# A change to a kernel

A Trainium2 kernel in raw Bass. Each change is traced through the code before it is run; then its result is given, and at the end why.

## The inputs

From the reference program:

~~~python
kernel_name = 'mk_audio_tower_d1_tok_audfeat512_r4_8bbcc0'
~~~

The reference program's inputs, by name, type and shape:

~~~text
x: float32 [8, 750, 128]
L0_tok_WQ: float32 [3, 128, 128]
L0_tok_WK: float32 [3, 128, 128]
L0_tok_WV: float32 [3, 128, 128]
L0_tok_BQ: float32 [128]
L0_tok_BK: float32 [128]
L0_tok_BV: float32 [128]
L0_attn_expand: float32 [128, 544]
L0_attn_project: float32 [256, 128]
L0_attn_position_bias_mult: float32 []
L0_ffn_router_w: float32 [64, 128]
L0_ffn_w1: float32 [512, 128]
L0_ffn_b1: float32 [512]
L0_ffn_w2: float32 [128, 512]
L0_ffn_b2: float32 [128]
~~~

## The kernel

This version passes the check below. Parts that the changes do not touch are left out, as marked.

~~~python
from contextlib import ExitStack
import concourse.bass as bass
from concourse import mybir
F32 = mybir.dt.float32
BF16 = mybir.dt.bfloat16
U32 = mybir.dt.uint32
ALU = mybir.AluOpType
ACT = mybir.ActivationFunctionType
AX = mybir.AxisListType
P = 128
B, LX = 8, 750
TAPS = 3
L = LX - TAPS + 1
NT = -(-L // P)
LP = NT * P
REST = L - (NT - 1) * P
HALF = L // 2
NH, DH = 8, 16
GH = 4
NG = NH // GH
KS = 6 * DH
# ... lines 22 to 28 stand in the diff
QUARTERS = 2 * NG
QT = NT // 2
QL = QT * P
QW = (QL, L - QL)
Q_PART = (0, 0, 0, 1, 1, 2)
K_PART = (0, 1, 2, 0, 1, 0)
def rows(t):
    return P if t < NT - 1 else REST
def plain_wait(eng, sem, value):
    eng.wait_ge(sem, value)
def token_attention(nc, ctx, hall, ahead, x, wq, wk, wv, bq, bk, bv):
    def sb(name, shape, dt):
        return ctx.enter_context(nc.sbuf_tensor(name, shape, dt))
    def psum(name, shape, dt):
        return ctx.enter_context(nc.psum_tensor(name, shape, dt))
    def sem(name):
        return ctx.enter_context(nc.semaphore(name))
    w_sb = {n: sb("w_" + n, [P, TAPS, P], F32) for n in "qkv"}
    b_col = {n: sb("b_" + n, [P, 1], F32) for n in "qk"}
    bv_row = sb("bv_row", [P, P], F32)
    ident = sb("ident", [P, P], F32)
    ident_bf = sb("ident_bf", [P, P], BF16)
    warm = sb("warm", [P, 1], F32)
    warm_in = sb("warm_in", [P, 512], BF16)
    xT = sb("xT", [P, 2, LX + 2], F32)
    qk_z = sb("qk_z", [P, 2, L], F32)
    qk_e = sb("qk_e", [P, 2, L], F32)
    parts = {n: sb("parts_" + n, [P, 3, LP], BF16) for n in "qk"}
    q_rep = sb("q_rep", [KM, 2, 2, NH, QL], BF16)
    k_rep = sb("k_rep", [KM, 2, NH, LP], BF16)
    v_z = sb("v_z", [P, NT * P], F32)
    v_e = sb("v_e", [P, NT * P], F32)
    v_hat = sb("v_hat", [P, 2, NT * NH, 32], F32)
    probs = sb("probs", [P, RING, QL], F32)
    out_T = sb("out_T", [P, NG, LP], F32)
    inv_sum = sb("inv_sum", [P, 2, 4 * GH], F32)
    neg_max = sb("neg_max", [P, 2, NH * NT], F32)
    neg_both = sb("neg_both", [P, GH * QT], F32)
    max_parts = sb("max_parts", [P, P], BF16)
    max_T = sb("max_T", [2 * GH * QT, P], BF16)
    ps_a = psum("ps_a", [P, 6, 512], F32)
    ps_pv = psum("ps_pv", [P, 512], F32)
    ps_misc = psum("ps_misc", [P, 512], F32)
    warm_set = sem("a_warm_set")
    loaded = {n: sem("a_loaded_" + n) for n in "qkv"}
    ident_steps = sem("a_ident_steps")
    ident_set = sem("a_ident_set")
    ones_set = sem("a_ones_set")
    v_padded = sem("a_v_padded")
    padded = sem("a_padded")
    x_loaded = [sem(f"a_x_loaded{u}") for u in range(2)]
    p_exp = sem("p_exp")
    p_neg = sem("p_neg")
    p_hi = sem("p_hi")
    p_res = sem("p_res")
    p_mid = sem("p_mid")
    p_split = sem("p_split")
    conv_full = sem("a_conv_full")
    z_copied = sem("a_z_copied")
    z_exped = sem("a_z_exped")
    z_negd = sem("a_z_negd")
    qk_elu = sem("a_qk_elu")
    part_1 = sem("a_part_1")
    qk_resid = sem("a_qk_resid")
    part_2 = sem("a_part_2")
    qk_split = sem("a_qk_split")
    v_ready = sem("a_v_ready")
    q_rep_done = [sem(f"a_q_rep_done{u}") for u in range(2)]
    k_rep_done = [sem(f"a_k_rep_done{g}") for g in range(NG)]
    sc_full = sem("b_sc_full")
    sc_max = sem("b_sc_max")
    mx_both = sem("b_mx_both")
    mx_hi = sem("b_mx_hi")
    mx_split = sem("b_mx_split")
    mx_turned = sem("b_mx_turned")
    mx_copied = sem("b_mx_copied")
    mx_rows = sem("b_mx_rows")
    st_full = sem("c_st_full")
    p_ready = sem("c_p_ready")
    pv_done = sem("c_pv_done")
    pv_copied = sem("c_pv_copied")
    o_turned = sem("c_o_turned")
    o_inv = sem("c_o_inv")
    o_done = sem("c_o_done")
    block = ctx.enter_context(nc.Block())
    PADDED = 6
    def passed(n, which):
        return 4 * n - 2 + ("q", "k", "v0", "v1").index(which) + 1
    def bank_of(n, i):
        if n == 0:
            return ps_a[:, i, :] if i < 5 else ps_pv
        return ps_a[:, 5, :] if (n, i) == (1, 1) else ps_misc
    REP = TERMS * 16
    def replicate_q(eng, n, u, t):
        eng.dma_start(q_rep[DH * t:DH * (t + 1), n % 2, u, :, :],
                      parts["q"][:, Q_PART[t], QL * u:QL * (u + 1)]).then_inc(q_rep_done[u], 16)
    def replicate_k(eng, n, g, t):
        eng.dma_start(k_rep[DH * t:DH * (t + 1), n % 2, GH * g:GH * (g + 1), :],
                      parts["k"][GH * DH * g:GH * DH * (g + 1), K_PART[t], :]).then_inc(k_rep_done[g], 16)
    def probs_step(it, s):
        cb, cs = (it, s - LAG) if s >= LAG else (it - 1, s + STEPS - LAG)
        return (cb, cs) if 0 <= cb < B else None
    def turns(it):
        return (13, 14, 16, 17) if it < B else (1, 2, LAG + 2, LAG + 3)
    def pair_slot(n):
        return ps_a[:, n // 2 % 3 * 2:n // 2 % 3 * 2 + 2, :]
    @block.sync
    def _(sp):
        def load_x(n):
            sp.dma_start(xT[:, n % 2, 0:LX], x[n, :, :]).then_inc(x_loaded[n % 2], 16)
        def load_w(n, w):
            sp.dma_start(w_sb[n][:, :, :], w).then_inc(loaded[n], 16)
        load_w("q", wq)
        load_x(0)
        sp.dma_start(b_col["q"][:, :], bq.rearrange("(c o) -> c o", o=1)).then_inc(loaded["q"], 16)
        ahead["load_mult"](sp)
        load_w("k", wk)
        sp.dma_start(b_col["k"][:, :], bk.rearrange("(c o) -> c o", o=1)).then_inc(loaded["k"], 16)
        load_w("v", wv)
        sp.dma_start(bv_row[:, :], bass.AP(tensor=bv.tensor, offset=0, ap=[[0, P], [1, P]])).then_inc(loaded["v"], 16)
        load_x(1)
        sp.wait_ge(padded, PADDED)
        for t, j in sorted(enumerate(Q_PART), key=lambda tj: tj[1]):
            sp.wait_ge((p_hi, p_mid, p_split)[j], 2)
            replicate_q(sp, 0, 0, t)
        for t in range(TERMS):
            replicate_q(sp, 0, 1, t)
        sp.wait_ge(p_split, 4)
        for t in range(TERMS):
            replicate_k(sp, 0, 1, t)
        def replicate_all_q(n):
            sp.wait_ge(qk_split, 2 * (n - 1) + 1)
            for u in range(2):
                if n > 1:
                    sp.wait_ge(p_ready, (n - 2) * 96 + 72 + 24 * u)
                for t in range(TERMS):
                    replicate_q(sp, n, u, t)
        def replicate_all_k(n):
            sp.wait_ge(qk_split, 2 * (n - 1) + 2)
            for g in range(NG):
                for t in range(TERMS):
                    replicate_k(sp, n, g, t)
        def maxima_rows(mb, k):
            g, u = k // 2, k % 2
            sp.wait_ge(mx_copied, mb * QUARTERS + k + 1)
            sp.dma_start(q_rep[KS:KM, mb % 2, u, GH * g:GH * g + GH, :], max_T[:, :]).then_inc(mx_rows, 16)
        for it in range(B):
            n = it + 1
            if it > 0:
                maxima_rows(it - 1, 3)
            maxima_rows(it, 0)
            if n < B:
                replicate_all_q(n)
            maxima_rows(it, 1)
            if n + 1 < B:
                sp.wait_ge(conv_full, CONVS * it + CONVS)
                load_x(n + 1)
            if n < B:
                replicate_all_k(n)
            maxima_rows(it, 2)
            if it == B - 1:
                ahead["load"](sp)
        maxima_rows(B - 1, 3)
    @block.gpsimd
    def _(pool):
        pool.memset(ident[:, :], 0.0).then_inc(ident_steps, 1)
        pool.wait_ge(ident_steps, 1)
        pool.affine_select(out=ident[:, :], in_=ident[:, :], compare_op=ALU.not_equal, fill=1.0, base=0,
                           pattern=[[-1, P]], channel_multiplier=1).then_inc(ident_steps, 1)
        pool.wait_ge(ident_steps, 2)
        pool.tensor_copy(ident_bf[:, :], ident[:, :]).then_inc(ident_set, 1)
        pool.wait_ge(ident_set, 1)
        def first_third(i):
            w, cols = i // 2, slice(HALF * (i % 2), HALF * (i % 2) + HALF)
            pool.wait_ge(p_mid, i + 1)
            pool.tensor_tensor(parts["qk"[w]][:, 2, cols], qk_e[:, w, cols], parts["qk"[w]][:, 1, cols], ALU.subtract).then_inc(p_split, 1)
        ahead["distances"](pool)
        for i in range(4):
            first_third(i)
        pool.wait_ge(p_split, 4)
        pool.memset(k_rep[KS:KM, :, :, :], 1.0).then_inc(ones_set, 1)
        pool.wait_ge(ones_set, 1)
        ahead["start_scales"](pool)
        def negative(n, which):
            t = {"q": qk_e[:, 0, :], "k": qk_e[:, 1, :], "v0": v_e[:, 0:4 * P], "v1": v_e[:, 4 * P:NT * P]}[which]
            pool.wait_ge(z_exped, passed(n, which))
            pool.tensor_scalar(t, t, 1.0, -1.0, ALU.min, ALU.add).then_inc(z_negd, 1)
# ... lines 216 to 241 left out
    def _(act):
        act.wait_ge(ident_set, 1)
        act.activation(warm[:, :], ident[:, 0:1], ACT.Exp)
        def first_exp(i):
# ... lines 246 to 249 left out
            act.activation(qk_e[:, w, cols], bank_of(0, i)[:, 0:HALF], ACT.Exp, bias=b_col["qk"[w]][:, 0:1]).then_inc(p_exp, 1)
# ... lines 251 to 258 left out
        def exp_qk(n, w):
# ... lines 260 to 262 left out
                act.wait_ge(qk_split, 2 * (n - 2) + i + 1)
            else:
                act.wait_ge(p_split, 2 * i + 2)
            act.activation(qk_e[:, i, :], qk_z[:, i, :], ACT.Exp).then_inc(z_exped, 1)
        def exp_v(n, r):
            t = slice(4 * r * P, (4, NT)[r] * P)
            act.wait_ge(z_copied, CONVS * n + 5 + r)
            if n > 0:
                act.wait_ge(v_ready, 2 * (n - 1) + r + 1)
            act.activation(v_e[:, t], v_z[:, t], ACT.Exp).then_inc(z_exped, 1)
        def high_part(n, w):
            i = "qk".index(w)
            act.wait_ge(qk_elu, 2 * (n - 1) + i + 1)
            for done in (q_rep_done if w == "q" else k_rep_done):
                act.wait_ge(done, REP * n)
            act.copy(parts[w][:, 0, 0:L], qk_z[:, i, :]).then_inc(part_1, 1)
        def middle_part(n, w):
            i = "qk".index(w)
            act.wait_ge(qk_resid, 2 * (n - 1) + i + 1)
            act.copy(parts[w][:, 1, 0:L], qk_e[:, i, :]).then_inc(part_2, 1)
        def maxima_turned(mb, k):
            m = mb * QUARTERS + k
            act.wait_ge(mx_turned, m + 1)
            if m > 0:
                act.wait_ge(mx_rows, 16 * m)
            act.copy(max_T[:, :], ps_misc[0:2 * GH * QT, 0:P // 2].bitcast(BF16)).then_inc(mx_copied, 1)
        def copy_output(cb, i):
            act.wait_ge(pv_done, cb * STEPS + NT * i + NT)
            u = i % 2
            act.copy(out_T[:, i // 2, QL * u:QL * u + QW[u]], ps_pv[:, 0:QW[u]]).then_inc(pv_copied, 1)
        def between(it, s):
            n = it + 1
            if s == 0 and it > 0:
                maxima_turned(it - 1, 3)
            if s in (6, 12, 18) and it < B:
                maxima_turned(it, s // 6 - 1)
            for cb in (it - 1, it):
                i = (s + (it - cb) * STEPS - LAG - 2 - (NT - 1)) / NT
                if 0 <= cb < B and i in range(4):
                    copy_output(cb, int(i))
            if n < B:
                if s == 6:
                    middle_part(n, "q")
                if s == 11:
                    exp_v(n, 0)
                if s == 13:
                    exp_v(n, 1)
        def after(it, s):
            n = it + 1
            if n < B:
                if s == 0:
                    exp_qk(n, "q")
                if s == 4:
                    high_part(n, "q")
                if s == 6:
                    exp_qk(n, "k")
                if s == 10:
                    high_part(n, "k")
                if s == 11:
                    middle_part(n, "k")
        ahead["bias_exp"](act, 0)
        first_exp(0)
        first_high(0)
        for i in range(1, 4):
            first_exp(i)
            first_middle(i - 1)
            first_high(i)
        first_middle(3)
        act.wait_ge(padded, PADDED)
        for t, j in sorted(enumerate(K_PART), key=lambda tj: tj[1]):
            act.wait_ge((p_hi, p_mid, p_split)[j], 4)
            replicate_k(act, 0, 0, t)
        exp_v(0, 0)
        exp_v(0, 1)
        ahead["bias_exp"](act, 1)
        for it in range(B + 1):
            for s in range(STEPS):
                c = probs_step(it, s)
                for j in range(GH):
                    if c and (it < B or j % 2 == 0):
# ... lines 343 to 350 stand in the diff
                        else:
                            act.activation(probs[0:rows(kt), n % RING, 0:w], ps_a[0:rows(kt), 3 + n % 3, 0:w], ACT.Exp,
                                           scale=DH ** -0.5).then_inc(p_ready, 1)
                    if j == 1:
                        between(it, s)
                after(it, s)
    @block.vector
    def _(dve):
        dve.memset(warm_in[:, :], 0.0625).then_inc(warm_set, 1)
        for n in "qk":
            dve.memset(parts[n][:, :, L:LP], 0.0).then_inc(padded, 1)
        dve.memset(out_T[:, :, L:LP], 1.0).then_inc(padded, 1)
        dve.memset(neg_max[:, :, :], 0.0).then_inc(padded, 1)
        dve.memset(max_parts[:, :], 0.0).then_inc(padded, 1)
        dve.memset(v_hat[:, :, :, DH:32], 0.0).then_inc(padded, 1)
        dve.wait_ge(padded, PADDED)
        dve.memset(v_hat[:, :, :, DH:DH + 1], 1.0).then_inc(v_padded, 1)
        def first_elu(i):
            w, cols = i // 2, slice(HALF * (i % 2), HALF * (i % 2) + HALF)
            dve.wait_ge(p_exp, i + 1)
            dve.tensor_scalar(qk_e[:, w, cols], qk_e[:, w, cols], 1.0, -1.0, ALU.min, ALU.add).then_inc(p_neg, 1)
            dve.wait_ge(p_neg, i + 1)
            dve.scalar_tensor_tensor(qk_z[:, w, cols], bank_of(0, i)[:, 0:HALF], b_col["qk"[w]][:, 0:1], qk_e[:, w, cols],
                                     ALU.add, ALU.max).then_inc(z_copied, 1)
        def first_residue(i):
            w, cols = i // 2, slice(HALF * (i % 2), HALF * (i % 2) + HALF)
            dve.wait_ge(p_hi, i + 1)
            dve.tensor_tensor(qk_e[:, w, cols], qk_z[:, w, cols], parts["qk"[w]][:, 0, cols], ALU.subtract).then_inc(p_res, 1)
        def copy_qk(n, i):
            w, cols = i // 2, slice(HALF * (i % 2), HALF * (i % 2) + HALF)
            dve.wait_ge(conv_full, CONVS * n + i + 1)
            if i % 2 == 0 and n > 1:
                dve.wait_ge(qk_resid, 2 * (n - 2) + w + 1)
            dve.tensor_scalar(qk_z[:, w, cols], bank_of(n, i)[:, 0:HALF], b_col["qk"[w]][:, 0:1], None, ALU.add).then_inc(z_copied, 1)
        def copy_v(n, r):
            t, nt = slice(4 * r * P, (4, NT)[r] * P), (4, 2)[r]
            if n == 0 and r == 0:
                dve.wait_ge(loaded["v"], 32)
            dve.wait_ge(conv_full, CONVS * n + 5 + r)
            dve.tensor_tensor(v_z[:, t].rearrange("p (n d) -> p n d", d=P),
                              bank_of(n, 4 + r)[:, 0:nt * P].rearrange("p (n d) -> p n d", d=P),
                              bv_row[:, :].unsqueeze(1).broadcast_to([P, nt, P]), ALU.add).then_inc(z_copied, 1)
        def elu_qk(n, w):
            i = "qk".index(w)
            dve.wait_ge(z_negd, passed(n, w))
            dve.tensor_tensor(qk_z[:, i, :], qk_z[:, i, :], qk_e[:, i, :], ALU.max).then_inc(qk_elu, 1)
        def elu_v(n, r):
            t, nt = slice(4 * r * P, (4, NT)[r] * P), (4, 2)[r]
            dve.wait_ge(z_negd, passed(n, f"v{r}"))
            if n > 1:
                dve.wait_ge(pv_done, (n - 1) * STEPS)
            dve.tensor_tensor(v_hat[:, n % 2, 4 * r * NH:(4 * r + nt) * NH, 0:DH],
                              v_z[:, t].rearrange("p (n d) -> p n d", d=DH),
                              v_e[:, t].rearrange("p (n d) -> p n d", d=DH), ALU.max).then_inc(v_ready, 1)
        def outputs(cb, g, r):
            nt, k = (4, 2)[r], cb * 4 + 2 * g + r + 1
            dve.wait_ge(o_turned, k)
            o = ps_misc[:, 0:nt * P].rearrange("p (n d) -> p n d", d=32)
            dve.reciprocal(inv_sum[:, r, 0:nt * GH], o[:, :, DH]).then_inc(o_inv, 1)
            dve.wait_ge(o_inv, k)
            h = hall[:, cb * LP + 4 * r * P:cb * LP + (4 * r + nt) * P].rearrange("p (t c) -> p t c", c=P)
            dve.tensor_tensor(h[:, :, GH * DH * g:GH * DH * (g + 1)].rearrange("p t (n d) -> p t n d", d=DH),
                              o[:, :, 0:DH].rearrange("p (t n) d -> p t n d", t=nt),
                              inv_sum[:, r, 0:nt * GH].rearrange("p (t n) -> p t n", t=nt).unsqueeze(3).broadcast_to([P, nt, GH, DH]),
                              ALU.mult).then_inc(o_done, 1)
        def maxima(mb, k):
            m, w = mb * QUARTERS + k, GH * QT
            dve.wait_ge(sc_max, mb * 72 + 18 * k + 18)
            if m > 0:
                dve.wait_ge(mx_turned, m)
            dve.tensor_tensor(neg_both[:, :], neg_max[:, 0, w * k:w * k + w], neg_max[:, 1, w * k:w * k + w], ALU.min).then_inc(mx_both, 1)
            dve.wait_ge(mx_both, m + 1)
            dve.tensor_copy(max_parts[:, 0:w], neg_both[:, :]).then_inc(mx_hi, 1)
            dve.wait_ge(mx_hi, m + 1)
            dve.tensor_tensor(max_parts[:, w:2 * w], neg_both[:, :], max_parts[:, 0:w], ALU.subtract).then_inc(mx_split, 1)
        def row_max(it, s, c):
            g, t, j = s // 12, s % 12 // 2, s % 2 * 2
            col = ((2 * g + t // QT) * GH + j) * QT + t % QT
            dve.wait_ge(sc_full, it * 72 + 3 * s + c + 1)
            if c < 2:
                col += c * QT
                dve.tensor_reduce(neg_max[0:rows(t), 0, col:col + 1], ps_a[0:rows(t), c, :], AX.X, ALU.max, negate=True).then_inc(sc_max, 1)
            else:
                dve.tensor_reduce(neg_max[0:rows(t), 1, col:col + QT + 1:QT],
                                  ps_a[0:rows(t), 2, 0:2 * (L - 512)].rearrange("p (a l) -> p a l", a=2),
# ... lines 436 to 464 left out
                if s in (18, 23):
                    elu_v(n, (s - 18) // 5)
            if 0 < it < B and s in (19, 20, 21, 22):
                if s == 19:
                    dve.wait_ge(o_done, it * 4)
                ahead["statistics"](dve, it - 1, plain_wait, s - 19)
        first_elu(0)
        first_residue(0)
        for i in range(1, 4):
            first_elu(i)
            first_residue(i)
        copy_v(0, 0)
        copy_v(0, 1)
        copy_qk(1, 0)
        ahead["bias_sigmoid"](dve)
        elu_v(0, 0)
        elu_v(0, 1)
        for it in range(B + 1):
            for s in range(STEPS):
                before(it, s)
                if it < B:
                    row_max(it, s, 0)
                between(it, s)
                if it < B:
                    row_max(it, s, 1)
                    row_max(it, s, 2)
    @block.tensor
    def _(pe):
        held = []
        def take(reader, value):
            if held:
                pe.wait_ge(*held.pop())
            held.append((reader, value))
            return ps_misc
        def scores_T(it, cb, cs, j):
            g, qh, kt = cs // 12, cs % 12 // NT, cs % NT
            n, h = GH * cs + j, GH * g + j
            out = ps_a[:, 3 + n % 3, :]
            if it == B:
                out = pair_slot(n)[:, j % 2, :]
                if j % 2 == 0 and n < GH * (STEPS - LAG) + 4:
                    pe.wait_ge(sc_max, it * 72)
                if j % 2 == 0 and n > GH * (STEPS - LAG):
                    pe.wait_ge(p_ready, cb * 96 + n - 4)
            elif cb > 0 or n >= 3:
                pe.wait_ge(p_ready, cb * 96 + n - 2)
            else:
                pe.wait_ge(z_copied, (4, 5, CONVS + 2)[n])
            if cb == 0 and n == 0:
                pe.wait_ge(ones_set, 1)
                pe.wait_ge(v_padded, 1)
            if kt == 0 and j == 0:
                pe.wait_ge(mx_rows, 16 * (cb * QUARTERS + cs // NT + 1))
            pe.matmul(out[0:rows(kt), 0:QW[qh]], k_rep[0:KM, cb % 2, h, kt * P:kt * P + rows(kt)],
                      q_rep[0:KM, cb % 2, qh, h, 0:QW[qh]], start=True, stop=True).then_inc(st_full, 1)
        def scores(it, s, c):
            g, t, j = s // 12, s % 12 // 2, s % 2 * 2
            if s > 0 or it > 0:
                pe.wait_ge(sc_max, it * 72 + 3 * s + c - 2)
            else:
                pe.wait_ge(z_copied, c + 1)
            if s % 12 == 0 and c == 0:
                pe.wait_ge(k_rep_done[g], REP * (it + 1))
            if s in (0, 2 * QT) and c == 0:
                pe.wait_ge(q_rep_done[t // QT], REP * (it + 1))
            for i in range(2) if c == 2 else (c,):
                h = GH * g + j + i
                out = ps_a[0:rows(t), 2, (L - 512) * i:(L - 512) * (i + 1)] if c == 2 else ps_a[0:rows(t), c, :]
                last = pe.matmul(out, q_rep[0:KS, it % 2, t // QT, h, t % QT * P:t % QT * P + rows(t)],
                                 k_rep[0:KS, it % 2, h, 512:L] if c == 2 else k_rep[0:KS, it % 2, h, 0:512], start=True, stop=True)
            last.then_inc(sc_full, 1)
        def apply(cb, cs):
            g, kt, w = cs // 12, cs % NT, QW[cs // NT % 2]
            pe.wait_ge(p_ready, cb * 96 + GH * cs + GH)
            if cs == 0:
                pe.wait_ge(v_ready, cb * 2 + 2)
            if kt == 0 and (cb > 0 or cs > 0):
                pe.wait_ge(pv_copied, cb * 4 + cs // NT)
            elif kt == 0:
                pe.wait_ge(z_copied, CONVS)
            for j in range(GH):
                n = GH * cs + j
                last = pe.matmul(ps_pv[32 * j:32 * j + 32, 0:w], v_hat[0:rows(kt), cb % 2, kt * NH + GH * g + j, :],
                                 probs[0:rows(kt), n % RING, 0:w], start=(kt == 0), stop=(kt == NT - 1), tile_position=(0, 32 * j))
            last.then_inc(pv_done, 1)
        def conv_tap(n, i, tap):
            if tap == 0 and n > 0 and (n, i) != (1, 1):
                take(z_copied, CONVS * n + i + 1)
            if tap == 0 and i == 0:
                pe.wait_ge(x_loaded[n % 2], 16 * (n // 2) + 16)
            if tap == 0 and n == 0 and i % 2 == 0:
                pe.wait_ge(loaded["qk"[i // 2]], 32)
            lo = tap + HALF * (i % 2)
            ins = pe.matmul(bank_of(n, i)[:, 0:HALF], w_sb["qk"[i // 2]][:, tap, :], xT[:, n % 2, lo:lo + HALF],
                            start=(tap == 0), stop=(tap == TAPS - 1))
            if tap == TAPS - 1:
                ins.then_inc(conv_full, 1)
        def conv_v(n, t):
            r = t // 4
            if t == 0 and n == 0:
                pe.wait_ge(loaded["v"], 32)
            if t % 4 == 0 and n > 0:
                take(z_copied, CONVS * n + 5 + r)
            for tap in range(TAPS):
                last = pe.matmul(bank_of(n, 4 + r)[0:rows(t), (t % 4) * P:(t % 4 + 1) * P],
                                 xT[:, n % 2, tap + t * P:tap + t * P + rows(t)],
                                 w_sb["v"][:, tap, :], start=(tap == 0), stop=(tap == TAPS - 1))
            if t in (3, NT - 1):
                last.then_inc(conv_full, 1)
        def turn_outputs(cb, g, r):
            nt = (4, 2)[r]
            bank = take(o_done, cb * 4 + 2 * g + r + 1)
            pe.wait_ge(pv_copied, cb * 4 + 2 * g + 2)
            for t in range(nt):
                last = pe.transpose(bank[:, t * P:(t + 1) * P], out_T[:, g, (4 * r + t) * P:(4 * r + t + 1) * P], ident[:, :])
            last.then_inc(o_turned, 1)
        def turn_maxima(mb, k):
            m = mb * QUARTERS + k
            bank = take(mx_copied, m + 1)
            pe.wait_ge(mx_split, m + 1)
            pe.transpose(bank[:, 0:P // 2].bitcast(BF16), max_parts[:, :], ident_bf[:, :]).then_inc(mx_turned, 1)
        def chunk(it, s):
            n = it + 1
            if n < B:
                if s < 6:
                    conv_tap(n, 2 + s // 3, s % 3)
                elif s < 12:
                    conv_v(n, s - 6)
            if n + 1 < B and s >= STEPS - AHEAD:
                conv_tap(n + 1, (s - 18) // 3, s % 3)
            if it > 0 and s in turns(it):
                k = turns(it).index(s)
                turn_outputs(it - 1, k // 2, k % 2)
        pe.wait_ge(warm_set, 1)
        for _ in range(9):
            pe.matmul(ps_pv[:, :], warm_in[:, 0:P], warm_in[:, :], start=True, stop=True)
        for i in range(4):
            for tap in range(TAPS):
                conv_tap(0, i, tap)
        for t in range(NT):
            conv_v(0, t)
        for i in range(2):
            for tap in range(TAPS):
                conv_tap(1, i, tap)
        pe.wait_ge(ident_set, 1)
        pe.wait_ge(padded, PADDED)
        for it in range(B + 1):
            for s in range(STEPS):
                c = probs_step(it, s)
                if it < B:
                    scores(it, s, 0)
                if c:
                    scores_T(it, *c, 0)
# ... lines 618 to 624 stand in the diff
                    turn_maxima(it - 1, 3)
                if s in (6, 12, 18) and it < B:
                    turn_maxima(it, s // 6 - 1)
                if it < B:
                    scores(it, s, 1)
                    scores(it, s, 2)
                if c:
                    scores_T(it, *c, 2)
                    scores_T(it, *c, 3)
                chunk(it, s)
QK = 16
E2 = 256
NE, CAP = 64, 128
FFN = 512
NF = FFN // P
EPS = 1e-5
NEG = -1e30
def gated_ahead(nc, ctx, hall, expand, project, pos_mult, router_T, w1_T, b1, w2_T, b2):
    def sb(name, shape, dt):
        return ctx.enter_context(nc.sbuf_tensor(name, shape, dt))
    def sem(name):
        return ctx.enter_context(nc.semaphore(name))
    expand_sb = sb("expand_sb", [P, 2 * QK + 2 * E2], F32)
    qk_w = sb("qk_w", [P, 2, 6, QK], F32)
    project_sb = sb("project_sb", [P, 2, P], F32)
    router_sb = sb("router_sb", [P, NE], F32)
    w1_sb = sb("w1_sb", [P, FFN], F32)
    w2_sb = sb("w2_sb", [P, NF, P], F32)
    b1_col = sb("b1_col", [P, NF], F32)
    b2_row = sb("b2_row", [P, P], F32)
    mult_col = sb("mult_col", [P, 1], F32)
    ident = sb("ident2", [P, P], F32)
    ident_bf = sb("ident2_bf", [P, P], BF16)
    mask_q = sb("mask_q", [P, P], BF16)
    mask_k = sb("mask_k", [P, P], BF16)
    before_bf = sb("before_bf", [P, P], BF16)
    ones_bf = sb("ones_bf", [P, P], BF16)
    expert_i = sb("expert_i", [P, NE], mybir.dt.int32)
    expert = sb("expert", [P, NE], F32)
    dist_i = sb("dist_i", [P, L], mybir.dt.int32)
    bias_fac = sb("bias_fac", [P, L], F32)
    take_out = sb("take_out", [KS, 2, 2], F32)
    half_neg = sb("half_neg", [P, NT], F32)
    mv2 = sb("mv2", [P, NT, 2], F32)
    st2 = sb("st2", [P, NT, 6], F32)
    rs = {n: sb("rs_" + n, [P, NT], F32) for n in ("v", "v2", "v3", "z", "zr", "znmr")}
    rs_all = sb("rs_all", [P, B * 3 * NT], F32)
    nx1 = sb("nx1", [P, NT, P], F32)
    nx2 = sb("nx2", [P, NT, P], F32)
    hn = sb("hn", [P, 2, NT, P], F32)
    loaded = sem("g_loaded")
    made = sem("g_made")
    by_term = sem("g_by_term")
    biased = sem("g_biased")
    mult_loaded = sem("g_mult_loaded")
    dist_made = sem("g_dist_made")
    N_MADE = 21
    N_DIST = 5
    S = {n: sem("g_" + n) for n in ("x_stat", "x_agg", "x_pool", "x_nx1", "x_nx2", "x_hn", "x_turned")}
    def scale(n, which, t=None):
        return rs_all[:, bass.ds((n * 3 + which) * NT + (t or 0), NT if t is None else 1)]
    def load(sp):
        for dst, src in ((expand_sb[:, :], expand), (project_sb[:, :, :], project.rearrange("(a p) n -> p a n", a=2)),
                         (router_sb[:, :], router_T), (w1_sb[:, :], w1_T), (w2_sb[:, :, :], w2_T.rearrange("(f p) n -> p f n", f=NF)),
                         (b1_col[:, :], b1), (b2_row[:, :], bass.AP(tensor=b2.tensor, offset=0, ap=[[0, P], [1, P]]))):
            sp.dma_start(dst, src).then_inc(loaded, 16)
    def load_mult(sp):
        sp.dma_start(mult_col[:, :], bass.AP(tensor=pos_mult.tensor, offset=0, ap=[[0, P], [1, 1]])).then_inc(mult_loaded, 16)
    def distances(pool):
        count = [0]
        def step(ins):
            count[0] += 1
            ins.then_inc(dist_made, 1)
            pool.wait_ge(dist_made, count[0])
        step(pool.iota(dist_i[:, :], pattern=[[-1, L]], base=0, channel_multiplier=1))
        step(pool.tensor_copy(bias_fac[:, :], dist_i[:, :]))
        pool.wait_ge(mult_loaded, 16)
        step(pool.tensor_scalar(mult_col[:, :], mult_col[:, :], -1.0, None, ALU.mult))
        step(pool.tensor_scalar(bias_fac[:, :], bias_fac[:, :], -1.0, mult_col[:, 0:1], ALU.mult, ALU.add))
        step(pool.tensor_scalar(bias_fac[:, :], bias_fac[:, :], 80.0, None, ALU.min))
# ... lines 705 to 725 left out
        for n, which, edges in ((0, 0, ((3, -1.0),)), (0, 1, ((5, -1.0),)),
                                (1, 0, ((1, -1.0), (3, 0.0), (4, -1.0), (5, 0.0))), (1, 1, ((2, -1.0), (3, 0.0)))):
# ... lines 728 to 732 left out
    def bias_exp(act, k):
# ... lines 734 to 737 left out
        act.activation(bias_fac[:, :], bias_fac[:, :], ACT.Exp).then_inc(biased, 1)
# ... lines 739 to 837 left out
def gated_units(nc, ctx, G, hall, out):
# ... lines 839 to 895 left out
    S = {n: sem("g_" + n) for n in (
        "x_nx2T", "x_qk", "x_part_a", "x_left", "x_part_b", "x_rep", "x_val", "x_gel", "x_vals", "x_loc", "x_gel_l", "x_localT",
        "y_sc", "y_max", "y_hi", "y_split", "y_turned_max", "y_maxT", "y_rows", "y_st", "y_raw", "y_p", "y_att",
        "y_inv", "y_norm", "y_turned", "y_attT", "y_proj", "y_h2",
        "z_stat", "z_agg", "z_var", "z_r", "z_nmr", "z_nx3_act", "z_nx3_dve", "z_turned", "z_nx3T", "z_logit", "z_lg", "z_top", "z_topi",
        "z_topf", "z_is", "z_d", "z_e", "z_sum", "z_p1", "z_p2", "z_w", "z_chosen", "z_weights", "z_ranked", "z_rank",
# ... lines 902 to 994 left out
    def _(act):
# ... lines 996 to 1031 left out
        def exponential(n, k):
            w = L - P * k
            act.wait_ge(S["y_st"], n * NT + k + 1)
            act.activation(p_raw[0:rows(k), p_off[k]:p_off[k] + w], flat("scores_T", n, k)[0:rows(k), 0:w], ACT.Exp,
                           scale=QK ** -0.5).then_inc(S["y_raw"], 1)
        def router_exp(n):
# ... lines 1038 to 1040 left out
            act.activation(lg_e[:, :, :], lg_d[:, :, :], ACT.Exp).then_inc(S["z_e"], 1)
# ... lines 1042 to 1051 left out
        for it in range(-1, B + 1):
# ... lines 1053 to 1072 left out
            if y or z:
                act.activation(table[:, 1:2], table[:, 0:1], ACT.Exp)
# ... lines 1075 to 1090 left out
    def _(dve):
# ... lines 1092 to 1127 left out
        def row_max(n, t):
            dve.wait_ge(S["y_sc"], n * NT + t + 1)
            dve.tensor_reduce(nmax[0:rows(t), t:t + 1], flat("scores", n, t)[0:rows(t), 0:min(P * (t + 1), L)],
# ... lines 1131 to 1183 left out
        def weigh(n, k):
            w = L - P * k
            dve.wait_ge(S["y_raw"], n * NT + k + 1)
            dve.tensor_tensor(p_T[0:rows(k), p_off[k]:p_off[k] + w], p_raw[0:rows(k), p_off[k]:p_off[k] + w],
                              bias_fac[0:rows(k), 0:w], ALU.mult).then_inc(S["y_p"], 1)
# ... lines 1189 to 1262 left out
    def _(pe):
# ... lines 1264 to 1309 left out
        def scores(n, t):
# ... lines 1311 to 1314 left out
            for a, b in pieces(0, w):
                diag = b == w
                last = pe.matmul(o[0:rows(t), a:b], qk_rep[0:KS, 0, t * P:t * P + rows(t)], qk_rep[0:KS, 1, a:b],
                                 start=True, stop=not diag)
                if diag:
                    last = pe.matmul(o[0:rows(t), t * P:w], ident_bf[0:rows(t), 0:rows(t)], mask_q[0:rows(t), 0:rows(t)],
# ... lines 1321 to 1326 left out
        def scores_T(n, k):
# ... lines 1328 to 1331 left out
            for a, b in pieces(0, w):
                diag = a == 0
                last = pe.matmul(o[0:rows(k), a:b], qk_rep[0:KM, 1, k * P:k * P + rows(k)], qk_rep[0:KM, 0, k * P + a:k * P + b],
                                 start=True, stop=not diag)
                if diag:
                    last = pe.matmul(o[0:rows(k), 0:rows(k)], ident_bf[0:rows(k), 0:rows(k)], mask_k[0:rows(k), 0:rows(k)],
                                     start=False, stop=True)
            last.then_inc(S["y_st"], 1)
        def attend(n):
            o = take("attend", n, 0, "y_norm", n + 1)
            pe.wait_ge(S["x_vals"], n * 2 + 2)
            for t in range(NT):
                pe.wait_ge(S["y_p"], n * NT + t + 1)
                c = 512 * (t // 3) + (P + 1) * (t % 3)
                for k in range(t + 1):
                    q = p_off[k] + P * (t - k)
                    last = pe.matmul(o[:, c:c + P + 1], p_T[0:rows(k), q:q + P], vals[0:rows(k), k, :],
# ... lines 1349 to 1380 left out
        def ranks(n):
            o = take("ranks", n, 0, "z_rank", n * 3 + 2)
            pe.wait_ge(S["z_chosen"], n + 1)
            for t in range(NT):
                for u in range(t + 1):
                    last = pe.matmul(o[:, t * NE:(t + 1) * NE], (before_bf if u == t else ones_bf)[0:rows(u), :],
                                     chosen[0:rows(u), u, :], start=(u == 0), stop=(u == t))
            for u in range(NT):
                last = pe.matmul(o[:, NT * NE:(NT + 1) * NE], ones_bf[0:rows(u), :], chosen[0:rows(u), u, :],
# ... lines 1390 to 1461 left out
def kernel(**inputs):
# ... lines 1463 to 1467 left out
    order = {"Q": [h * DH + d for d in range(DH) for h in range(NH)],
             "K": [(g * GH + j) * DH + d for g in range(NG) for d in range(DH) for j in range(GH)],
# ... lines 1470 to 1489 left out
~~~

## The check

Each version is built for the chip and then run in the instruction-level simulator with its race detector on. The run must end, and the outputs must be finite and agree with the reference within bounds. A version can fail by a data race, a semaphore race, a deadlock, NaN or inf, wrong values, a read of memory that it has not written, or a refusal by the build. The simulator fills memory that was never written with NaN and refuses most reads of bytes that still belong to an earlier tile.

## Change 1, to the kernel above

~~~diff
--- before.py
+++ after.py
@@ -22,7 +22,7 @@
 KM = KS + 2
 STEPS = NG * 2 * NT
 LAG = 9
-RING = 16
+RING = 20
 CONVS = 6
 AHEAD = 6
 TERMS = 6
@@ -343,8 +343,8 @@
                         cb, cs = c
                         n, kt, w = GH * cs + j, cs % NT, QW[cs // NT % 2]
                         act.wait_ge(st_full, cb * 96 + n + (2 if it == B else 1))
-                        if j == 0 and (cb > 0 or cs >= 4):
-                            act.wait_ge(pv_done, cb * STEPS + cs - 3)
+                        if j == 0 and (cb > 0 or cs >= 5):
+                            act.wait_ge(pv_done, cb * STEPS + cs - 4)
                         if it == B:
                             act.activation(probs[0:rows(kt), n % RING:n % RING + 2, 0:w], pair_slot(n)[0:rows(kt), :, 0:w],
                                            ACT.Exp, scale=DH ** -0.5).then_inc(p_ready, 2)
@@ -618,7 +618,8 @@
                     scores_T(it, *c, 1)
                 p = s - LAG - 2
                 cb, cs = (it, p) if p >= 0 else (it - 1, p + STEPS)
-                if 0 <= cb < B and cs % 2 == 1:
+                if 0 <= cb < B and cs % 3 == 2:
+                    apply(cb, cs - 2)
                     apply(cb, cs - 1)
                     apply(cb, cs)
                 if s == 0 and it > 0:
~~~

### Trace

1. The hunks.
- `RING` 16 → 20: shape of `probs`, slot index `n % RING` on ScalarE and in `apply`.
- ScalarE wait on `pv_done`: guard `cs >= 5`, value `cb * STEPS + cs - 4`.
- TensorE: `apply` runs in threes at `cs % 3 == 2`; touches `p_ready`, `pv_done`, `pv_copied`, `v_ready`, `ps_pv`.

2. Constants. L = 748, NT = 6, STEPS = 24, GH = 4, so n = 4·cs + j runs 0..95 per batch. QL = 384. `pv_done` rises by 1 per `apply`, so a value of `cb*24 + c + 1` means apply(cb, c) is complete.

3. Space. `probs` grows by 4 × 384 × 4 = 6144 bytes a partition, from 24576 to 30720. Parts of the allocation in `gated_units` are left out, so the total cannot be formed. The printed attention and `gated_ahead` tensors come to roughly 135 KiB plus `hall`.

4. Slots. 20 slots hold 5 steps of 4. Step cs writes slots 4·(cs % 5) .. +3. Call cs % 5 the group. The pair write `n % RING:n % RING + 2` has n even, at most slot 18:20, so it stays in bounds.

5. Within a batch. The writer of step cs reuses the group of step cs−5. It waits `pv_done >= cb*24 + cs - 4`, which is apply(cb, cs−5) complete. For cs = 5, cb = 0 the value is 1, apply(0,0). For cs = 23 it is 19, apply(0,18), and 18 % 5 = 3 = 23 % 5. This wait closes reuse inside a batch.

6. Across batches: does the group sequence continue? `n` restarts at 0 for each cb. With 16 slots, 96 % 16 = 0 and the ring ran on without a break. With 20, 96 % 20 = 16. Batch 0 ends with cs 19, 20, 21, 22, 23 in groups 4, 0, 1, 2, 3. Batch 1 starts at cs 0 in group 0.
- (1,0) overwrites group 0, last read by apply(0,20). That needs `pv_done >= 21`. The wait is `24 + 0 - 4 = 20`, which is only apply(0,19).
- (1,1): group 1, apply(0,21), needs 22, waits 21.
- (1,2): needs 23, waits 22.
- (1,3): needs 24, waits 23.
- (1,4): group 4, apply(0,19), needs 20, waits 24, which is sufficient.
The first four steps are each one short on `pv_done`.

7. Does the other wait, `st_full`, close the gap? The activation waits `st_full >= cb*96 + n + 1`, the completion of its own `scores_T`. The Trainium skill, page "PSUM — Partial Sum Buffer", states that matmuls start and complete in program order, so any `apply` issued before that `scores_T` is complete. On TensorE at step s the order is scores_T j=0, j=1, then the applies with p = s − 11, then j=2, j=3. Step (cb,cs) runs at s = cs + 9.
- (1,0) at it=1, s=9. apply(0,18..20) is issued at p = −4, s=7, before it. Closed.
- (1,1) at it=1, s=10. apply(0,21..23) is issued at p = −1, cs = 23, which is s=10, after scores_T j=0 and j=1. Open for j=0,1; j=2,3 follow the applies.
- (1,2) and (1,3) at s=11, 12 come after those applies. Closed.

8. The open case in numbers. ScalarE at (1,1), j=0, n=4: it waits `st_full >= 101` and `pv_done >= 21`, then writes `probs[0:128, 4, 0:384]`. apply(0,21) reads `probs[0:128, 84 % 20 = 4, 0:364]`, and slot 5 for j=1. `pv_done` reached 21 at s=7. apply(0,21) waits only `p_ready >= 88`, met at ScalarE's s=6, and kt = 3, so there is no `pv_copied` wait. ScalarE's earlier waits concern TensorE work issued before this point: `copy_output` at s=10 has i = (10+24−16)/6 = 3 and waits `pv_done >= 24`, but `between` runs after j == 1, so after both writes. The lines of `after(1,9)` add nothing. The writes to slots 4 and 5 are unordered against the reads of apply(0,21). The same happens at every batch boundary.

9. Deadlock? The last apply of a triple at step s needs `p_ready` for cs = s−11, which ScalarE produces at its step s−2. ScalarE at step s waits for apply(s−14), which is issued at the latest at s−14+2+11 = s−1, before TensorE needs anything of ScalarE's step s. There is no cycle here.

10. `copy_output` waits for apply(6i+5). 5, 11, 17 and 23 are all 2 mod 3, so they are issued at s = 6i+16 as before. The next kt = 0 apply waits on `pv_copied` at s+3, after that copy. The last batch's apply(7,21..23) falls at it=8, s=10, so all 24 applies per batch are issued. `turn_outputs` at s=13 or s=11 follows the copy at s=10.

11. Weighing. No deadlock appears, and a space refusal is not shown by the printed lines. The missing order of step 8 exists on every schedule, first at it=1, s=10: ScalarE's write of slot 4 against TensorE's read in apply(0,21). Wrong values could follow from it but come later. The forecast is a data race on `probs`.

Verdict before the run: it fails with a data race (chance of passing: 5 in 100).

### Result

The version failed with a data race.

~~~text
RaceCondition: Single-core race (core 0)
WRITE(probs) without proper synchronization with prior op READ(probs) which is PE instruction #422, but this WRITE is only synchronized with PE instructions through #420.
Prior Instruction I-5285 :  PE Matmult wait:S[c_p_ready]>=88 out=[dt.float32@ps_pv_set:[[512, 32], [1, 364]]] in=[dt.float32@probs_set+1536:[[7680, 128], [1, 364]], dt.float32@v_hat_set+896:[[3072, 128], [1, 32]]] start_tensor_calc=False stop_tensor_calc=False tile_size=(128, 32) tile_position=(0, 0) 
Current Instruction I-1022 : ACT Activation wait:S[c_pv_done]>=21 out=[dt.float32@probs_set+1536:[[7680, 128], [1, 384]]] in=[dt.float32@ps_a_set+2048:[[3072, 128], [1, 384]], 0, 0.25, 0] func=ActivationFunctionType.Exp  update:S[c_p_ready]++1
~~~

## Trying a fix

Steps 6 to 8 found this fault. `I-5285` is apply(0,21), waiting 88, reading slot 4; `I-1022` is the write of (1,1), waiting 21 where 22 is needed. A slot index continuing across batches, on ScalarE and in `apply`, makes `cs - 4` right everywhere.

~~~diff
--- before.py
+++ after.py
@@ -343,12 +343,13 @@
                         cb, cs = c
                         n, kt, w = GH * cs + j, cs % NT, QW[cs // NT % 2]
+                        slot = (cb * GH * STEPS + n) % RING
                         act.wait_ge(st_full, cb * 96 + n + (2 if it == B else 1))
                         if j == 0 and (cb > 0 or cs >= 5):
                             act.wait_ge(pv_done, cb * STEPS + cs - 4)
                         if it == B:
-                            act.activation(probs[0:rows(kt), n % RING:n % RING + 2, 0:w], pair_slot(n)[0:rows(kt), :, 0:w],
+                            act.activation(probs[0:rows(kt), slot:slot + 2, 0:w], pair_slot(n)[0:rows(kt), :, 0:w],
                                            ACT.Exp, scale=DH ** -0.5).then_inc(p_ready, 2)
                         else:
-                            act.activation(probs[0:rows(kt), n % RING, 0:w], ps_a[0:rows(kt), 3 + n % 3, 0:w], ACT.Exp,
+                            act.activation(probs[0:rows(kt), slot, 0:w], ps_a[0:rows(kt), 3 + n % 3, 0:w], ACT.Exp,
                                            scale=DH ** -0.5).then_inc(p_ready, 1)
                     if j == 1:
@@ -544,5 +545,5 @@
                 pe.wait_ge(z_copied, CONVS)
             for j in range(GH):
-                n = GH * cs + j
+                n = GH * (cb * STEPS + cs) + j
                 last = pe.matmul(ps_pv[32 * j:32 * j + 32, 0:w], v_hat[0:rows(kt), cb % 2, kt * NH + GH * g + j, :],
                                  probs[0:rows(kt), n % RING, 0:w], start=(kt == 0), stop=(kt == NT - 1), tile_position=(0, 32 * j))
~~~

Every write now reuses the slots of exactly five steps earlier, also across batches, and its wait counts that step's `apply`. Pair writes still start at an even slot of at most 18. The PSUM indices and counts stay as they were. ScalarE at step s needs an `apply` issued by s-1, so no cycle appears. The first run built, so space holds. The remaining risk is an earlier dependence in left-out lines. Chance of passing: 93 in 100.

The patched version passed the check.

The run confirms that the patch cures the race with the ring of 20 and the triples kept; it was not run on a chip. "Every write now reuses" is false for the first five steps of batch 0, which reuse nothing. Keeping the restarting index and raising the wait by one for `cs` 0 to 3 when `cb > 0` is another place to mend, not run. It would tie ScalarE more closely to TensorE there.

## Why change 1 failed

The rule comes from the code: the writer of a slot must be ordered after the last reader of that slot, by its own wait on `pv_done` or by another wait, and a fixed distance of as many steps as the ring holds (five here) is enough by itself only while the slot order runs on across batches. Before the change 16 divided the 96 writes of a batch, so the restart at slot 0 left no break.

A chip would be exposed too (not run): the Trainium skill, "Trainium Architecture — The Big Picture", says the engines synchronize only through semaphores.

The trace in hindsight. Step 6 found the break at the batch boundary. Steps 7 and 8 decided the case: they narrowed it to cb=1, cs=1 and gave the slot, waits and width that the message confirms. Steps 9 and 10 found no deadlock, and the patched version ran to its end.

Step 3 is false in "roughly 135 KiB plus `hall`". The printed attention tensors add to 139,644 bytes and those of `gated_ahead` to 30,380, together 170,024 bytes, about 166 KiB a partition. That step also rested on left-out allocations. The result settles its doubt: the build accepted `RING = 20`. The slot 5 pair of step 8 is not in the message.

To carry over. When a ring is resized and its index restarts with each batch, check that the size divides the writes per batch. If it does not, recompute the last reader of each slot for the first steps of the next batch and compare it with the wait value. Where the value falls short, the write is still safe if another wait orders it after that reader, as `st_full` does for three of the four steps here.
